# A change to a kernel

A Trainium2 kernel in raw Bass. Each change is traced through the code before it is run; then its result is given, and at the end why.

## The inputs

From the reference program:

~~~python
kernel_name = 'mk_adj_preln_d2_adj_r2_454f95'
~~~

The reference program's inputs, by name, type and shape:

~~~text
x: float32 [4096, 128]
adj: int32 [4096, 4096]
L0_gnn_Wq: float32 [128, 128]
L0_gnn_Wk: float32 [128, 128]
L0_gnn_Wv: float32 [128, 128]
L0_gnn_weightr: float32 [128, 128]
L0_gnn_weightd: float32 [128, 128]
L0_gnn_bias: float32 [128]
L1_gnn_weight: float32 [128, 128]
L1_gnn_weight_a1: float32 [128, 1]
L1_gnn_weight_a2: float32 [128, 1]
~~~

## The kernel

This version passes the check below. Parts that the changes do not touch are left out, as marked.

~~~python
from contextlib import ExitStack
import concourse.bass as bass
from concourse import mybir
from concourse.alu_op_type import AluOpType as ALU
F32 = mybir.dt.float32
F32R = mybir.dt.float32r
BF16 = mybir.dt.bfloat16
I32 = mybir.dt.int32
ACT = mybir.ActivationFunctionType
AX = mybir.AxisListType
P = 128
N = 4096
D = 128
HEADS = 2
DH = D // HEADS
CH = 512
NCH = N // CH
NT = N // P
TPC = CH // P
GROUPS = N // CH
UNITS = TPC * GROUPS
WIDE = 2 * CH
WIDES = N // WIDE
STAGES = 4
EPS = 1e-5
MASKED = -float(2 ** 53)
SCALE = float(DH) ** -0.5
FACTOR_STEPS = 5
SLOPE0 = 0.01
SLOPE1 = 0.2
LOWEST = -3.0e38
FIRST_UNIT, LAST_UNIT = 4, 29
TURN = LAST_UNIT + 2
FIRST_TOP, LAST_TOP = 3, 25
PROJECT = 4
AHEAD = 3
def spread(count, first, last, m):
    return [v for v in range(count) if first + v * (last - first + 1) // count == m]
def halves_at(m):
    return spread(HEADS * UNITS, FIRST_UNIT, LAST_UNIT, m)
def tops_at(m):
    return spread(TPC * WIDES, FIRST_TOP, LAST_TOP, m)
def need(engine, semaphore, value):
    if not isinstance(value, int) or value > 0:
        engine.wait_ge(semaphore, value)
def over_chunks(body):
    def run(engine):
        body(0, 0)
        with engine.Fori(0, (NCH - 2) // 2) as i:
            body(i * 2 + 1, 1)
            body(i * 2 + 2, 0)
        body(NCH - 1, (NCH - 1) % 2)
    return run
def build(nc, x, adj, wq, wk, wv, wo, bias, w1, a12, out):
    q_dram = nc.dram_tensor("q_scaled", (D, N), F32, kind="Internal").ap()
    f1_dram = nc.dram_tensor("f1", (NT, P), F32, kind="Internal").ap()
    x1_dram = nc.dram_tensor("x1", (P, NT, D), F32, kind="Internal").ap()
    mask_dram = nc.dram_tensor("mask", (NCH, P, TPC, N), BF16, kind="Internal").ap()
    with ExitStack() as keep:
        def sb(name, shape, dt, ctx=keep):
            return ctx.enter_context(nc.sbuf_tensor(name, shape, dt))
        shared = dict(
            values=sb("values", [P, NT, D], F32),
            mask=sb("mask_sb", [P, 2, TPC, N], BF16),
            ident=sb("ident", [P, P], F32),
            ident16=sb("ident16", [P, P], BF16),
            ident_r=sb("ident_r", [P, P], F32R),
            ones=sb("ones", [P, P], F32),
            stats=sb("stats", [P, NT, 6], F32),
            moments=sb("moments", [P, NT, 2], F32),
            rstd=sb("rstd", [P, NT], F32),
            std=sb("std", [P, NT], F32),
            newton=sb("newton", [P, NT], F32),
            probs=sb("probs", [P, 2, HEADS, CH], F32),
        )
        shared["nodes_ready"] = keep.enter_context(nc.semaphore("nodes_ready"))
        with ExitStack() as ctx:
            layer0(nc, ctx, shared, x, adj, wq, wk, wv, wo, bias, q_dram, mask_dram, x1_dram)
        with ExitStack() as ctx:
            layer1(nc, ctx, shared, w1, a12, mask_dram, x1_dram, f1_dram, out)
def aggregate(nc, T, tiles):
    for t in tiles:
        last = nc.vector.bn_aggr(T["moments"][:, t, :], T["stats"][:, t, :])
    return last
def norm_factors(nc, dve, T, tiles, part, chain, sqrt_done, var_ready):
    some = slice(tiles[0], tiles[-1] + 1)
    nc.vector.tensor_scalar(T["newton"][:, some], T["moments"][:, some, 1], EPS, None,
                            ALU.add).then_inc(var_ready, 1)
    dve.wait_ge(sqrt_done, part + 1)
    rstd, std, newton = T["rstd"][:, some], T["std"][:, some], T["newton"][:, some]
    chain(nc.vector.reciprocal(rstd, std))
    chain(nc.vector.tensor_tensor(std, rstd, rstd, ALU.mult))
    chain(nc.vector.tensor_tensor(std, std, newton, ALU.mult))
    chain(nc.vector.tensor_scalar(std, std, -0.5, 1.5, ALU.mult, ALU.add))
    chain(nc.vector.tensor_tensor(rstd, rstd, std, ALU.mult))
def chained(dve, semaphore):
    count = [0]
    def chain(instruction):
        count[0] += 1
        instruction.then_inc(semaphore, 1)
        dve.wait_ge(semaphore, count[0])
    return chain
def layer0(nc, ctx, T, x, adj, wq, wk, wv, wo, bias, q_dram, mask_dram, x1_dram):
    def sb(name, shape, dt):
        return ctx.enter_context(nc.sbuf_tensor(name, shape, dt))
    def sem(name):
        return ctx.enter_context(nc.semaphore("l0_" + name))
    values, mask, probs = T["values"], T["mask"], T["probs"]
    ident, ident16, ident_r, ones = T["ident"], T["ident16"], T["ident_r"], T["ones"]
    spare = mask[:, 1].rearrange("p t m -> p (t m)").bitcast(F32)
    nodes = spare[:, 0:NT * D].rearrange("p (t d) -> p t d", d=D)
    centred = spare[:, NT * D:NT * D + 2 * CH].rearrange("p (b n) -> p b n", b=2)
    ht = spare[:, NT * D + 2 * CH:NT * D + 4 * CH].rearrange("p (b n) -> p b n", b=2)
    k_split = [sb(f"k_split{h}", [P, N], F32R) for h in range(HEADS)]
    k_one = [sb(f"k_one{h}", [DH + 1, N], F32R) for h in range(HEADS)]
    q_high = [sb(f"q_high{h}", [P, 2, CH], F32R) for h in range(HEADS)]
    q_low = [sb(f"q_low{h}", [DH + 1, 2, CH], F32R) for h in range(HEADS)]
    q_raw = sb("q_raw", [P, HEADS, CH], F32)
    sums = sb("sums", [P, HEADS, CH], F32)
    staged = sb("staged", [P, STAGES, CH], I32)
    row_max = sb("row_max", [P, HEADS, TPC, GROUPS], F32)
    pause = sb("pause", [P, 1], F32)
    top = sb("top", [P, HEADS * TPC], F32)
    neg_max = sb("neg_max", [P, HEADS * TPC, DH + 1], F32R)
    w_k = sb("w_k", [P, HEADS, 2 * DH], F32)
    w_q = sb("w_q", [P, D], F32)
    w_v = sb("w_v", [P, D], F32)
    w_now = sb("w_now", [P, D], F32)
    bias_all = sb("bias_all", [P, D], F32)
    y = sb("y", [P, CH], F32)
    y_act = sb("y_act", [P, CH], F32)
    attended = sb("attended", [P, CH], F32)
    rden = sb("rden", [P, CH], F32)
    weighed = sb("weighed", [P, CH], F32)
    x_rows = sb("x_rows", [P, CH], F32)
    row_stats = sb("row_stats", [P, TPC, 6], F32)
    nodes1 = mask[:, 0].rearrange("p t m -> p (t m)").bitcast(F32)[:, 0:NT * D]
    scores = [ctx.enter_context(nc.psum_tensor(f"scores{b}", [P, HEADS, CH], F32)) for b in range(2)]
    rough = ctx.enter_context(nc.psum_tensor("rough", [P, HEADS, CH], F32))
    weighted = ctx.enter_context(nc.psum_tensor("weighted", [P, CH], F32))
    misc = ctx.enter_context(nc.psum_tensor("misc", [P, CH], F32))
    rough_banks = [rough[:, 0, :], rough[:, 1, :], misc[:]]
    ps_t = weighted
# ... lines 144 to 147 left out
    ident_made, consts = sem("ident"), sem("consts")
    stats_done, var_ready, sqrt_done, norm_chain = sem("stats"), sem("var"), sem("sqrt"), sem("chain")
    centred_ready, turned, ht_ready = sem("centred"), sem("turned"), sem("ht")
    projected, k_high_done, k_done, q_done, v_done = (
        sem("projected"), sem("k_high"), sem("k"), sem("q"), sem("v"))
    q_stored, q_raw_loaded = sem("q_stored"), sem("q_raw")
    q_high_done, q_low_done = sem("q_high"), sem("q_low")
    adj_loaded = [sem(f"adj{s}") for s in range(STAGES)]
    mask_done, mask_stored = sem("mask"), sem("mask_stored")
    pool_converted, dve_converted = sem("pool_converted"), sem("dve_converted")
    rough_done, rough_read = sem("rough"), sem("rough_read")
# ... lines 159 to 161 left out
    den_done, epilogue, out_done = sem("den"), sem("epilogue"), sem("out")
    attended_done, weighed_done, k_one_done = sem("attended"), sem("weighed"), sem("k_one")
    stats1_done = sem("stats1")
    x_rows_loaded, x1_stored = sem("x_rows"), sem("x1_stored")
    x_t = x.rearrange("(c p) d -> p c d", p=P)
    adj_t = adj.rearrange("(c p) m -> c p m", p=P)
    NORM_PARTS = [range(2 * TPC), range(2 * TPC, NT)]
    LAG = 2
    PER_GROUP = TPC * HEADS
    NEPI = 3
    with nc.Block() as block:
        @block.sync
        def _(sp):
            for k in range(NCH):
                sp.dma_start(nodes[:, k * TPC:(k + 1) * TPC, :],
                             x_t[:, k * TPC:(k + 1) * TPC, :]).then_inc(x_loaded[k], 16)
            sp.dma_start(bias_all[:], bias.partition_broadcast(P)).then_inc(b_loaded, 16)
            def load_adjacency(c, units=range(UNITS)):
                for u in units:
                    g, j = u // TPC, u % TPC
                    if not (isinstance(c, int) and c == 0):
                        sp.wait_ge(mask_done, c * UNITS + (u - STAGES + 1))
                    elif j < TPC - 1:
# ... lines 185 to 190 left out
            def load_q(c):
                need(sp, q_low_done, c * HEADS)
                for h in range(HEADS):
                    for twice in range(2):
                        sp.dma_start(q_raw[twice * DH:(twice + 1) * DH, h, :],
                                     q_dram[h * DH:(h + 1) * DH, bass.ts(c, CH)]).then_inc(q_raw_loaded, 16)
# ... lines 197 to 201 left out
            def chunk(c, par):
                more = not isinstance(c, int) or c + 1 < NCH
                if more:
                    load_q(c + 1)
                    load_adjacency(c + 1, range(STAGES))
                sp.wait_ge(mask_done, (c + 1) * UNITS)
                sp.dma_start(mask_dram[bass.ds(c, 1)].rearrange("o p t m -> (o p) t m"),
                             mask[:, par]).then_inc(mask_stored, 16)
                if more:
                    load_adjacency(c + 1, range(STAGES, UNITS))
                else:
                    sp.wait_ge(scores_done, c * NT)
                    sp.wait_ge(x1_stored, (NCH - 2) * 16)
                    before = (NCH - 2) * CH
                    sp.dma_start(nodes1[:, 0:before], x1_dram.rearrange("p t d -> p (t d)")[:, 0:before]
                                 ).then_inc(T["nodes_ready"], 16)
                if not isinstance(c, int) or c > 0:
                    store_x1(c - 1)
                load_x(c)
            def store_x1(e):
                sp.wait_ge(epilogue, (e + 2) * NEPI)
                sp.dma_start(x1_dram[:, bass.ds(e * TPC, TPC), :],
                             y[:].rearrange("p (t d) -> p t d", t=TPC)).then_inc(x1_stored, 16)
                if isinstance(e, int) and e >= NCH - 2:
                    sp.dma_start(nodes1[:, e * CH:(e + 1) * CH], y[:]).then_inc(T["nodes_ready"], 16)
            def load_x(e):
                need(sp, x1_stored, e * 16)
# ... lines 229 to 234 left out
            sp.wait_ge(x1_stored, 16 * NCH)
            sp.wait_ge(mask_stored, 16 * NCH)
        @block.gpsimd
        def _(pool):
            nc.gpsimd.memset(ident[:], 0.0).then_inc(ident_made, 1)
            pool.wait_ge(ident_made, 1)
            nc.gpsimd.affine_select(out=ident[:], in_=ident[:], compare_op=ALU.not_equal, fill=1.0,
                                    base=0, pattern=[[-1, P]], channel_multiplier=1).then_inc(ident_made, 1)
            pool.wait_ge(ident_made, 2)
            nc.gpsimd.tensor_copy(ident16[:], ident[:]).then_inc(ident_made, 1)
            pool.wait_ge(ident_made, 3)
            nc.gpsimd.tensor_copy(ident_r[:], ident[:]).then_inc(ident_made, 1)
            pool.wait_ge(ident_made, 4)
            for h in range(HEADS):
                nc.gpsimd.memset(k_one[h][DH:DH + 1, :].bitcast(F32), 1.0).then_inc(ident_made, 1)
                pool.wait_ge(ident_made, 5 + h)
            for g in range(GROUPS):
                for j in range(TPC - 1):
                    pool.wait_ge(adj_loaded[j], (g + 1) * 16)
                    need(pool, pool_converted, g * (TPC - 1) + j)
                    nc.gpsimd.tensor_scalar(mask[:, 0, j, g * CH:(g + 1) * CH], staged[:, j, :],
                                            0.0, MASKED, ALU.is_le, ALU.mult).then_inc(pool_converted, 1)
            pool.wait_ge(pool_converted, GROUPS * (TPC - 1))
            def chunk(c, par):
                for m in range(NT):
                    pool.wait_ge(exp_done, c * NT + (m + 1))
                    if m == 0:
                        need(pool, den_done, c)
                        nc.gpsimd.tensor_tensor(sums[:, 0, :], probs[:, 0, 0, :],
                                                ones[:, 0:1].broadcast_to([P, CH]), ALU.mult).then_inc(sum_done[0], 1)
                    else:
                        pool.wait_ge(sum_done[0], c * NT + m)
                        nc.gpsimd.tensor_tensor(sums[:, 0, :], sums[:, 0, :], probs[:, m % 2, 0, :],
                                                ALU.add).then_inc(sum_done[0], 1)
            over_chunks(chunk)(pool)
        @block.scalar
        def _(act):
            def round_q(c, par):
                act.wait_ge(q_raw_loaded, (c + 1) * 64)
                for h in range(HEADS):
                    nc.scalar.activation(q_high[h][:, par, :], q_raw[:, h, :],
                                         ACT.Copy).then_inc(q_high_done, 1)
            for h in range(HEADS):
                for twice in range(2):
                    act.dma_start(w_k[:, h, twice * DH:(twice + 1) * DH],
                                  wk[:, h * DH:(h + 1) * DH]).then_inc(w_loaded, 16)
            act.dma_start(w_q[:], wq).then_inc(w_loaded, 16)
            act.dma_start(w_v[:], wv).then_inc(w_loaded, 16)
            def root(part):
                tiles = NORM_PARTS[part]
                some = slice(tiles[0], tiles[-1] + 1)
                act.wait_ge(var_ready, part + 1)
                nc.scalar.activation(T["std"][:, some], T["newton"][:, some], ACT.Sqrt).then_inc(sqrt_done, 1)
            def relu_turned(k):
                act.wait_ge(turned, k + 1)
                need(act, projected, 4 * (k - 1))
                nc.scalar.activation(ht[:, k % 2, :], ps_t[:], ACT.Relu).then_inc(ht_ready, 1)
            root(0)
            relu_turned(0)
            for k in range(NCH):
                cols = slice(k * CH, (k + 1) * CH)
                for h in range(HEADS):
                    act.wait_ge(projected, 4 * k + h + 1)
                    nc.scalar.activation(k_split[h][:, cols], ps_k[h], ACT.Copy).then_inc(k_high_done, 1)
                    nc.scalar.activation(k_one[h][0:DH, cols], ps_k[h][0:DH, :],
                                         ACT.Copy).then_inc(k_one_done, 1)
                if k == 0:
                    root(1)
                act.wait_ge(projected, 4 * k + 3)
                need(act, q_stored, 16 * k)
                nc.scalar.activation(y[:], ps_q, ACT.Copy, scale=SCALE).then_inc(q_done, 1)
                act.wait_ge(q_done, k + 1)
                act.dma_start(q_dram[:, cols], y[:]).then_inc(q_stored, 16)
                if k + 1 < NCH:
# ... lines 309 to 314 left out
            def max_rows(c, par):
                act.wait_ge(max_turned, c + 1)
                for h in range(HEADS):
                    nc.scalar.activation(q_low[h][DH:DH + 1, par, :], rough[DH:DH + 1, h, :],
                                         ACT.Copy).then_inc(max_row, 1)
            max_rows(0, 0)
            def chunk(c, par):
                first = isinstance(c, int) and c == 0
                more = not isinstance(c, int) or c + 1 < NCH
                for m in range(NT):
                    s = c * NT + m
                    act.wait_ge(scores_done, s + 1)
                    need(act, pv_done, s - 1)
                    need(act, sum_done[0], s - 1)
                    need(act, sum_done[1], s - 1)
                    nc.scalar.activation(probs[:, m % 2], scores[m % 2][:], ACT.Exp).then_inc(exp_done, 1)
                    if m == 0 and not first:
                        act.wait_ge(pv_done, c * NT)
                        nc.scalar.activation(attended[:], weighted[:], ACT.Copy).then_inc(attended_done, 1)
                    if more and m == 1:
                        round_q(c + 1, 1 - par)
                    if more and m == TURN:
                        max_rows(c + 1, 1 - par)
            over_chunks(chunk)(act)
            act.wait_ge(pv_done, NCH * NT)
            nc.scalar.activation(attended[:], weighted[:], ACT.Copy).then_inc(attended_done, 1)
        @block.vector
        def _(dve):
            chain = chained(dve, norm_chain)
            nc.vector.memset(ones[:], 1.0).then_inc(consts, 1)
            nc.vector.memset(neg_max[:].bitcast(F32), 0.0).then_inc(consts, 1)
            def norm(part):
                tiles = NORM_PARTS[part]
                for t in tiles:
                    if t % TPC == 0:
                        dve.wait_ge(x_loaded[t // TPC], 16)
                    last = nc.vector.bn_stats(T["stats"][:, t, :], nodes[:, t, :])
                last.then_inc(stats_done, 1)
                dve.wait_ge(stats_done, 2 * part + 1)
                aggregate(nc, T, tiles).then_inc(stats_done, 1)
                dve.wait_ge(stats_done, 2 * part + 2)
                norm_factors(nc, dve, T, tiles, part, chain, sqrt_done, var_ready)
            def centre(k):
                need(dve, turned, k - 1)
                for j in range(TPC):
                    t = k * TPC + j
                    last = nc.vector.tensor_scalar(centred[:, k % 2, j * P:(j + 1) * P], nodes[:, t, :],
                                                   T["moments"][:, t, 0:1], T["rstd"][:, t:t + 1],
                                                   ALU.subtract, ALU.mult)
                last.then_inc(centred_ready, 1)
            def convert(c, par, u):
                g, j = u // TPC, u % TPC
                dve.wait_ge(adj_loaded[u % STAGES], (c * GROUPS + (g + 1)) * 16)
                nc.vector.tensor_scalar(mask[:, par, j, g * CH:(g + 1) * CH], staged[:, u % STAGES, :],
                                        0.0, MASKED, ALU.is_le, ALU.mult).then_inc(mask_done, 1)
            def tops(c, par, halves, m):
                summed = m == 0
                for v in halves:
# ... lines 373 to 376 left out
                    dve.wait_ge(rough_done, c * UNITS * HEADS + (v + 1))
                    if h == 0 and u + 1 < UNITS:
                        convert(c, par, u + 1)
                    elif not summed:
                        sum_head1(c - 1, m - 1)
                        summed = True
                    else:
                        nc.vector.memset(pause[:], 0.0)
                    bank = rough_banks[v % 3]
                    nc.vector.tensor_tensor_reduce(
                        out=bank, in0=bank, in1=mask[:, par, j, g * CH:(g + 1) * CH],
                        scale=1.0, scalar=LOWEST, op0=ALU.add, op1=ALU.max,
                        accum_out=row_max[:, h, j, g:g + 1]).then_inc(rough_read, 1)
                if not summed:
                    sum_head1(c - 1, m - 1)
            def maxima(c):
# ... lines 393 to 396 left out
                nc.vector.tensor_scalar(neg_max[:, :, DH], top[:], -1.0, None,
                                        ALU.mult).then_inc(max_done, 1)
            def lower_q(c, par):
                for h in range(HEADS):
                    dve.wait_ge(q_high_done, c * HEADS + (h + 1))
                    nc.vector.tensor_tensor(q_low[h][0:DH, par, :], q_raw[0:DH, h, :],
                                            q_high[h][0:DH, par, :].bitcast(F32),
                                            ALU.subtract).then_inc(q_low_done, 1)
            def convert_first(g):
                j = TPC - 1
                dve.wait_ge(adj_loaded[j], (g + 1) * 16)
                nc.vector.tensor_scalar(mask[:, 0, j, g * CH:(g + 1) * CH], staged[:, j, :],
                                        0.0, MASKED, ALU.is_le, ALU.mult).then_inc(dve_converted, 1)
            def top_first(v):
                u, h = v // HEADS, v % HEADS
# ... lines 412 to 426 left out
            for k in range(NCH + LAG):
# ... lines 428 to 430 left out
                for h in range(HEADS):
                    if k < NCH:
                        cols = slice(k * CH, (k + 1) * CH)
                        dve.wait_ge(k_high_done, HEADS * k + h + 1)
                        nc.vector.tensor_tensor(k_split[h][DH:P, cols], ps_k[h][DH:P, :],
                                                k_split[h][DH:P, cols].bitcast(F32),
                                                ALU.subtract).then_inc(k_done, 1)
                    for v in halves[2 + 2 * h:4 + 2 * h]:
                        top_first(v)
# ... lines 440 to 448 left out
            dve.wait_ge(dve_converted, GROUPS)
            nc.vector.memset(pause[:], 0.0).then_inc(mask_done, UNITS)
            dve.wait_ge(consts, 2)
            maxima(0)
            nc.vector.memset(y_act[:], 0.0).then_inc(epilogue, NEPI)
            def sum_head1(c, m):
                dve.wait_ge(exp_done, c * NT + (m + 1))
                if m == 0:
                    need(dve, den_done, c)
                    nc.vector.tensor_copy(sums[:, 1, :], probs[:, 0, 1, :]).then_inc(sum_done[1], 1)
                else:
                    dve.wait_ge(sum_done[1], c * NT + m)
                    nc.vector.tensor_tensor(sums[:, 1, :], sums[:, 1, :], probs[:, m % 2, 1, :],
                                            ALU.add).then_inc(sum_done[1], 1)
            def divide(e):
                dve.wait_ge(den_done, e + 1)
                nc.vector.reciprocal(rden[:], misc[:]).then_inc(weighed_done, 1)
                dve.wait_ge(attended_done, e + 1)
                dve.wait_ge(weighed_done, 2 * e + 1)
                nc.vector.tensor_tensor(weighed[:], attended[:], rden[:], ALU.mult).then_inc(weighed_done, 1)
            def finish(e):
                before = (e + 1) * NEPI
# ... lines 471 to 479 left out
                dve.wait_ge(epilogue, before + 2)
                nc.vector.tensor_tensor(y[:], x_rows[:], y_act[:], ALU.add).then_inc(epilogue, 1)
                dve.wait_ge(epilogue, before + NEPI)
                for j in range(TPC):
# ... lines 484 to 486 left out
                nc.vector.tensor_scalar(T["stats"][:, bass.ds(e * TPC, TPC), :], row_stats[:], 1.0, None,
                                        ALU.mult).then_inc(stats1_done, 1)
            def chunk(c, par):
                first = isinstance(c, int) and c == 0
                more = not isinstance(c, int) or c + 1 < NCH
                for m in range(NT):
                    halves = halves_at(m) if more else []
                    if m > 0 and not halves:
                        sum_head1(c, m - 1)
                    if m == 2 and not first:
                        divide(c - 1)
                    if m == PROJECT and not first:
                        finish(c - 1)
                    if more:
                        if m == FIRST_UNIT:
                            need(dve, mask_stored, c * 16)
                            convert(c + 1, 1 - par, 0)
                        if halves:
                            tops(c + 1, 1 - par, halves, m)
                        if m == LAST_UNIT + 1:
                            maxima(c + 1)
                            lower_q(c + 1, 1 - par)
                    elif m == 8:
                        dve.wait_ge(stats1_done, 2 * (NCH - 1))
                        aggregate(nc, T, range(NT - TPC))
                sum_head1(c, NT - 1)
            over_chunks(chunk)(dve)
            divide(NCH - 1)
            finish(NCH - 1)
        @block.tensor
        def _(pe):
# ... lines 518 to 521 left out
            def turn(k):
                pe.wait_ge(centred_ready, k + 1)
                need(pe, ht_ready, k)
                for j in range(TPC):
                    cols = slice(j * P, (j + 1) * P)
                    last = nc.tensor.transpose(ps_t[:, cols], centred[:, k % 2, cols], ident[:])
                last.then_inc(turned, 1)
            def rough_scores(c, par, v):
                u, h = v // HEADS, v % HEADS
# ... lines 531 to 628 left out
            def chunk(c, par):
                first = isinstance(c, int) and c == 0
                more = not isinstance(c, int) or c + 1 < NCH
                for m in range(NT):
                    score(c, par, m)
                    if more:
                        if m == FIRST_UNIT:
                            pe.wait_ge(q_high_done, (c + 2) * HEADS)
                        if m == TURN:
                            turn_maxima(c + 1)
                        for v in halves_at(m)[:1]:
                            if v == 2 and not first:
                                pe.wait_ge(epilogue, (c + 1) * NEPI)
                            rough_scores(c + 1, 1 - par, v)
                    if m == 0 and not first:
                        weigh(c - 1, NT - 1)
                    if m == 1 and not first:
                        denominators(c - 1)
                        pe.wait_ge(attended_done, c)
                    if m == PROJECT and not first:
                        project(c - 1)
                    if m > 0:
                        weigh(c, m - 1)
                    if more:
                        for v in halves_at(m)[1:]:
                            if v == 2 and not first:
                                pe.wait_ge(epilogue, (c + 1) * NEPI)
                            rough_scores(c + 1, 1 - par, v)
# ... lines 657 to 660 left out
def layer1(nc, ctx, T, w1, a12, mask_dram, x1_dram, f1_dram, out):
    def sb(name, shape, dt):
        return ctx.enter_context(nc.sbuf_tensor(name, shape, dt))
    def sem(name):
        return ctx.enter_context(nc.semaphore("l1_" + name))
    values, mask = T["values"], T["mask"]
    ident, ident16, ident_r, ones = T["ident"], T["ident16"], T["ident_r"], T["ones"]
    nodes = mask[:, 0].rearrange("p t m -> p (t m)").bitcast(F32)[:, 0:NT * D]
    nodes = nodes.rearrange("p (t d) -> p t d", d=D)
    x1_rows = sb("x1_rows", [P, CH], F32)
    centred = sb("centred", [P, NCH, CH], F32)
    ht = sb("ht", [P, 2, CH], F32)
    RING = 4
    probs = T["probs"][:].rearrange("p a b n -> p (a b) n")
    relu = sb("relu", [P, RING, CH], F32)
    w_hf = sb("w_hf", [P, D + 2], F32)
    w_ht = sb("w_ht", [P, D], F32)
# ... lines 678 to 697 left out
    scores = [ctx.enter_context(nc.psum_tensor(f"e{b}", [P, CH], F32)) for b in range(RING)]
    weighted = ctx.enter_context(nc.psum_tensor("weighted1", [P, CH], F32))
    misc = ctx.enter_context(nc.psum_tensor("misc1", [P, CH], F32))
    rows = ctx.enter_context(nc.psum_tensor("rows", [P, CH], F32))
    ps_f = ctx.enter_context(nc.psum_tensor("ps_f", [P, CH], F32))
# ... lines 703 to 706 left out
    f1_turned, f1_ready, f1_stored = sem("f1_turned"), sem("f1_ready"), sem("f1_stored")
    f1_loaded = [sem("f1_loaded0"), sem("f1_loaded1")]
    x1_loaded, stored = sem("x1"), sem("stored")
    w_loaded, consts, w_turned, w_copied, w_folded = (
        sem("w_loaded"), sem("consts"), sem("w_turned"), sem("w_copied"), sem("w_folded"))
    stats_done, var_ready, sqrt_done, norm_chain = sem("stats"), sem("var"), sem("sqrt"), sem("chain")
    centred_ready = [sem("centred0"), sem("centred1")]
    turned, ht_ready = sem("turned"), sem("ht")
    projected, h_done, f_done, all_done = sem("projected"), sem("h"), sem("f"), sem("all")
    f_scaled = sem("f_scaled")
    mask_loaded = [[sem(f"mask{par}{j}") for j in range(TPC)] for par in range(2)]
    top_done, shift_done, shift_turned, shift_copied = (
        sem("top"), sem("shift"), sem("shift_turned"), sem("shift_row"))
# ... lines 720 to 723 left out
    def mask_loads(c, par):
        return (c + (2 - par)) // 2 * 16
    NSH = 6
    NEPI = 2
    out_t = out.rearrange("(t p) d -> p t d", p=P)
    with nc.Block() as block:
        @block.sync
        def _(sp):
            sp.dma_start(w_hf[:, 0:D], w1).then_inc(w_loaded, 16)
            sp.dma_start(a_col[:], a12).then_inc(w_loaded, 16)
            def load_mask(c, par):
                need(sp, scores_done, (c - 1) * NT)
                for j in range(TPC):
                    sp.dma_start(mask[:, 1 - par, j, :], mask_dram[bass.ds(c, 1), :, j, :]
                                 .rearrange("o p m -> (o p) m")).then_inc(mask_loaded[par][j], 16)
            def load_f1(c, par):
                need(sp, relu_done, (c - 1) * NT)
                sp.dma_start(f1_now[:, par, :], f1_dram[bass.ds(c * TPC, TPC), :]
                             .rearrange("t p -> (t p)").partition_broadcast(P)).then_inc(f1_loaded[par], 16)
            def store(e):
                sp.wait_ge(epilogue, (e + 2) * NEPI)
                sp.dma_start(out_t[:, bass.ds(e * TPC, TPC), :],
                             result[:].rearrange("p (t d) -> p t d", t=TPC)).then_inc(stored, 16)
            def load_x1(e):
                need(sp, stored, e * 16)
                sp.dma_start(x1_rows[:].rearrange("p (t d) -> p t d", t=TPC),
                             x1_dram[:, bass.ds(e * TPC, TPC), :]).then_inc(x1_loaded, 16)
            load_mask(0, 0)
            sp.wait_ge(f1_ready, 1)
            sp.dma_start(f1_dram, f1_rows[:]).then_inc(f1_stored, 16)
            sp.wait_ge(f1_stored, 16)
            load_f1(0, 0)
            def chunk(c, par):
                first = isinstance(c, int) and c == 0
                more = not isinstance(c, int) or c + 1 < NCH
                if more:
                    if first:
                        for b in range(2):
                            sp.wait_ge(centred_ready[b], NCH // 2)
                    load_mask(c + 1, 1 - par)
                    load_f1(c + 1, 1 - par)
                if not first:
                    store(c - 1)
                load_x1(c)
            over_chunks(chunk)(sp)
            store(NCH - 1)
            sp.wait_ge(stored, 16 * NCH)
        @block.gpsimd
        def _(pool):
            nc.gpsimd.memset(ones_r[:].bitcast(F32), 1.0).then_inc(consts, 1)
            nc.gpsimd.memset(shift_row[:].bitcast(F32), 0.0).then_inc(consts, 1)
            nc.gpsimd.memset(result[:], 0.0).then_inc(epilogue, NEPI)
            pool.wait_ge(T["nodes_ready"], 48)
            pool.wait_ge(norm_chain, FACTOR_STEPS)
            for k in range(1, NCH, 2):
                for j in range(TPC):
                    t = k * TPC + j
                    last = nc.gpsimd.tensor_scalar(centred[:, k, j * P:(j + 1) * P], nodes[:, t, :],
                                                   T["moments"][:, t, 0:1], T["rstd"][:, t:t + 1],
                                                   ALU.subtract, ALU.mult)
                last.then_inc(centred_ready[k % 2], 1)
            def chunk(c, par):
                for m in range(NT):
                    pool.wait_ge(exp_done, c * NT + (m + 1))
                    if m == 0:
                        need(pool, den_done, c)
                        nc.gpsimd.tensor_tensor(sums[:], probs[:, 0, :],
                                                ones[:, 0:1].broadcast_to([P, CH]), ALU.mult).then_inc(sum_done, 1)
                    else:
                        pool.wait_ge(sum_done, c * NT + m)
                        nc.gpsimd.tensor_tensor(sums[:], sums[:], probs[:, m % RING, :],
                                                ALU.add).then_inc(sum_done, 1)
            over_chunks(chunk)(pool)
        @block.scalar
        def _(act):
            act.wait_ge(var_ready, 1)
            nc.scalar.activation(T["std"][:], T["newton"][:], ACT.Sqrt).then_inc(sqrt_done, 1)
            def relu_turned(k):
                act.wait_ge(turned, k + 1)
                need(act, projected, 2 * (k - 1))
                nc.scalar.activation(ht[:, k % 2, :], ps_t[k % 2][:], ACT.Relu).then_inc(ht_ready, 1)
            relu_turned(0)
            for k in range(NCH):
                cols = slice(k * CH, (k + 1) * CH)
                if k + 1 < NCH:
                    relu_turned(k + 1)
                act.wait_ge(projected, 2 * k + 1)
                nc.scalar.activation(f2_all[:, cols], ps_f2[k % 2][:], ACT.Copy).then_inc(all_done, 1)
                act.wait_ge(projected, 2 * k + 2)
                for pair in range(2):
                    tiles = slice(k * TPC + 2 * pair, k * TPC + 2 * pair + 2)
                    last = nc.scalar.activation(values[:, tiles, :], ps_hf[k % 2][pair][:, :, 0:D], ACT.Copy)
                last.then_inc(h_done, 1)
            def copy_shift(c, par):
                act.wait_ge(shift_turned, c + 1)
                nc.scalar.activation(shift_row[0:2, par, :], rows[0:2, :], ACT.Copy).then_inc(shift_copied, 1)
            act.wait_ge(consts, 2)
            act.wait_ge(f_scaled, 3)
            def relu_of(c, par, m):
                if m == 0:
                    act.wait_ge(f1_loaded[par], mask_loads(c, par))
                need(act, arg_done, c * NT + (m - RING + 1))
                nc.scalar.activation(relu[:, m % RING, :], f1_now[:, par, :], ACT.Relu,
                                     bias=f2_relu[:, m:m + 1], scale=1.0 - SLOPE1).then_inc(relu_done, 1)
            def exp_of(c, m):
                s = c * NT + m
                act.wait_ge(arg_done, s + 1)
                need(act, pv_done, s - RING + 1)
                need(act, sum_done, s - RING + 1)
                nc.scalar.activation(probs[:, m % RING, :], arg[:, m % RING, :], ACT.Exp,
                                     bias=f2_exp[:, m:m + 1]).then_inc(exp_done, 1)
            for m in range(AHEAD):
                relu_of(0, 0, m)
            copy_shift(0, 0)
            def chunk(c, par):
                first = isinstance(c, int) and c == 0
                more = not isinstance(c, int) or c + 1 < NCH
                for m in range(NT):
                    if m + AHEAD < NT:
                        relu_of(c, par, m + AHEAD)
                    elif more:
                        relu_of(c + 1, 1 - par, m + AHEAD - NT)
                    if more and m == LAST_TOP + 2:
                        copy_shift(c + 1, 1 - par)
                    exp_of(c, m)
                    if m == 0 and not first:
                        act.wait_ge(pv_done, c * NT)
                        nc.scalar.activation(attended[:], weighted[:], ACT.Copy).then_inc(attended_done, 1)
            over_chunks(chunk)(act)
            act.wait_ge(pv_done, NCH * NT)
            nc.scalar.activation(attended[:], weighted[:], ACT.Copy).then_inc(attended_done, 1)
        @block.vector
        def _(dve):
            chain = chained(dve, norm_chain)
            aggregate(nc, T, range(NT - TPC, NT)).then_inc(stats_done, 1)
            dve.wait_ge(stats_done, 1)
            norm_factors(nc, dve, T, range(NT), 0, chain, sqrt_done, var_ready)
            dve.wait_ge(T["nodes_ready"], 48)
            def centre(k):
                for j in range(TPC):
                    t = k * TPC + j
                    last = nc.vector.tensor_scalar(centred[:, k, j * P:(j + 1) * P], nodes[:, t, :],
                                                   T["moments"][:, t, 0:1], T["rstd"][:, t:t + 1],
                                                   ALU.subtract, ALU.mult)
                last.then_inc(centred_ready[0], 1)
            centre(0)
            centre(2)
            dve.wait_ge(w_turned, 1)
            nc.vector.tensor_copy(w_ht[:], rows[:, 0:P]).then_inc(w_copied, 1)
            dve.wait_ge(w_turned, 2)
            nc.vector.tensor_copy(w_hf[:, D:D + 2], ps_f[:, 0:2]).then_inc(w_copied, 1)
            dve.wait_ge(w_copied, 2)
            nc.vector.tensor_scalar(w_f2all[:], ones[:], w_hf[:, D + 1:D + 2], None,
                                    ALU.mult).then_inc(w_folded, 1)
            def top_waits(c, par, units, first):
                for u in units:
# ... lines 880 to 883 left out
            def top_of(c, par, u, slot):
                j, g = u // WIDES, u % WIDES
                nc.vector.tensor_tensor_reduce(
                    out=junk[:, slot % 4, :], in0=f2_all[:, g * WIDE:(g + 1) * WIDE],
                    in1=mask[:, 1 - par, j, g * WIDE:(g + 1) * WIDE],
                    scale=1.0, scalar=LOWEST, op0=ALU.add, op1=ALU.max,
                    accum_out=row_max[:, j, g:g + 1]).then_inc(top_done, 1)
            centre(4)
            centre(6)
            def tops_first(g, tiles):
                dve.wait_ge(all_done, (g + 1) * (WIDE // CH))
                for j in tiles:
                    top_waits(0, 0, [j * WIDES + g], g * TPC + j)
                    top_of(0, 0, j * WIDES + g, g * TPC + j)
            for k in range(NCH):
                dve.wait_ge(h_done, k + 1)
                for pair in range(2):
                    tiles = slice(k * TPC + 2 * pair, k * TPC + 2 * pair + 2)
                    last = nc.vector.tensor_copy(f_col[:, tiles, :], ps_hf[k % 2][pair][:, :, D:D + 2])
                last.then_inc(f_done, 1)
                if k > 1:
                    tops_first(k // 2 - 1, range(TPC // 2) if k % 2 == 0 else range(TPC // 2, TPC))
            dve.wait_ge(f_done, NCH)
            nc.vector.tensor_scalar(f2_relu[:], f_col[:, :, 1], 1.0 - SLOPE1, None, ALU.mult).then_inc(f_scaled, 1)
            nc.vector.tensor_scalar(f2_exp[:], f_col[:, :, 1], SLOPE1, None, ALU.mult).then_inc(f_scaled, 1)
            nc.vector.tensor_scalar(f1_slope[:], f_col[:, :, 0], SLOPE1, None, ALU.mult).then_inc(f_scaled, 1)
            dve.wait_ge(f1_turned, 1)
            nc.vector.tensor_copy(f1_rows[:], rows[0:NT, 0:P]).then_inc(f1_ready, 1)
            tops_first(WIDES - 1, range(TPC))
            dve.wait_ge(f_scaled, 3)
            def shift_of(c):
                steps = [0]
                def step(instruction):
                    steps[0] += 1
                    instruction.then_inc(shift_done, 1)
                    dve.wait_ge(shift_done, c * NSH + steps[0])
# ... lines 920 to 928 left out
                nc.vector.tensor_tensor(shift[:, :, 1], tops[:, 0, :], shift[:, :, 0].bitcast(F32),
                                        ALU.subtract).then_inc(shift_done, 1)
            shift_of(0)
            def finish(e):
# ... lines 933 to 943 left out
            def chunk(c, par):
                first = isinstance(c, int) and c == 0
                more = not isinstance(c, int) or c + 1 < NCH
                for m in range(NT):
                    if m == 6 and not first:
                        finish(c - 1)
                    tops = tops_at(m) if more else []
                    dve.wait_ge(relu_done, c * NT + (m + 1))
                    dve.wait_ge(scores_done, c * NT + (m + 1))
                    top_waits(c + 1, 1 - par, tops, tops[0] if tops else 0)
                    need(dve, exp_done, c * NT + (m - RING + 1))
                    nc.vector.tensor_tensor(arg[:, m % RING, :], scores[m % RING][:], relu[:, m % RING, :],
                                            ALU.add).then_inc(arg_done, 1)
                    for u in tops:
                        top_of(c + 1, 1 - par, u, u)
                    if more and m == LAST_TOP + 1:
                        shift_of(c + 1)
            over_chunks(chunk)(dve)
            finish(NCH - 1)
        @block.tensor
        def _(pe):
            pe.wait_ge(w_loaded, 32)
            nc.tensor.transpose(rows[:, 0:P], w_hf[:, 0:D], ident[:]).then_inc(w_turned, 1)
            pe.wait_ge(w_copied, 1)
            nc.tensor.matmul(ps_f[:, 0:2], w_ht[:], a_col[:], start=True, stop=True).then_inc(w_turned, 1)
            pe.wait_ge(w_folded, 1)
            def turn(k):
                pe.wait_ge(centred_ready[k % 2], k // 2 + 1)
                need(pe, ht_ready, k - 1)
                for j in range(TPC):
                    cols = slice(j * P, (j + 1) * P)
                    last = nc.tensor.transpose(ps_t[k % 2][:, cols], centred[:, k, cols], ident[:])
                last.then_inc(turned, 1)
            turn(0)
            for k in range(NCH):
# ... lines 979 to 1013 left out
            def weigh(c, m):
                pe.wait_ge(exp_done, c * NT + (m + 1))
                nc.tensor.matmul(weighted[:], values[:, m, :], probs[:, m % RING, :], start=(m == 0),
                                 stop=(m == NT - 1)).then_inc(pv_done, 1)
# ... lines 1018 to 1032 left out
            def chunk(c, par):
                first = isinstance(c, int) and c == 0
                more = not isinstance(c, int) or c + 1 < NCH
                for m in range(NT):
                    if m + AHEAD < NT:
                        score(c, par, m + AHEAD)
                    elif more:
                        score(c + 1, 1 - par, m + AHEAD - NT)
                    if more and m == LAST_TOP + 2:
                        turn_shift(c + 1)
                    if m == 0 and not first:
                        weigh(c - 1, NT - 1)
                    if m == 1 and not first:
                        denominators(c - 1)
                        pe.wait_ge(attended_done, c)
                    if m > 0:
                        weigh(c, m - 1)
                    if m == 2 and not first:
                        turn_out(c - 1)
# ... lines 1052 to 1056 left out
def kernel(x, adj, L0_gnn_Wq, L0_gnn_Wk, L0_gnn_Wv, L0_gnn_weightr, L0_gnn_weightd, L0_gnn_bias,
# ... lines 1058 to 1069 left out
    args = [nc.dram_tensor(n, a.shape, mybir.dt.from_np(a.dtype), kind="ExternalInput").ap()
            for n, a in arrays.items()]
    out = nc.dram_tensor("out", (N, D), F32, kind="ExternalOutput").ap()
# ... lines 1073 to 1076 left out
~~~

## The check

Each version is built for the chip and then run in the instruction-level simulator with its race detector on. The run must end, and the outputs must be finite and agree with the reference within bounds. A version can fail by a data race, a semaphore race, a deadlock, NaN or inf, wrong values, a read of memory that it has not written, or a refusal by the build. The simulator fills memory that was never written with NaN and refuses most reads of bytes that still belong to an earlier tile.

## Change 1, to the kernel above

~~~diff
--- before.py
+++ after.py
@@ -25,11 +25,10 @@
 EPS = 1e-5
 MASKED = -float(2 ** 53)
 SCALE = float(DH) ** -0.5
-FACTOR_STEPS = 5
 SLOPE0 = 0.01
 SLOPE1 = 0.2
 LOWEST = -3.0e38
-FIRST_UNIT, LAST_UNIT = 4, 29
+FIRST_UNIT, LAST_UNIT = 5, 29
 TURN = LAST_UNIT + 2
 FIRST_TOP, LAST_TOP = 3, 25
 PROJECT = 4
@@ -73,6 +72,9 @@
             newton=sb("newton", [P, NT], F32),
             probs=sb("probs", [P, 2, HEADS, CH], F32),
         )
+        place = shared["mask"][:, 0].rearrange("p t m -> p (t m)").bitcast(F32)
+        shared["nodes"] = place[:, 0:NT * D]
+        shared["centred"] = place[:, NT * D:2 * NT * D].rearrange("p (k n) -> p k n", k=NCH)
         shared["nodes_ready"] = keep.enter_context(nc.semaphore("nodes_ready"))
         with ExitStack() as ctx:
             layer0(nc, ctx, shared, x, adj, wq, wk, wv, wo, bias, q_dram, mask_dram, x1_dram)
@@ -81,6 +83,12 @@
 def aggregate(nc, T, tiles):
     for t in tiles:
         last = nc.vector.bn_aggr(T["moments"][:, t, :], T["stats"][:, t, :])
+    return last
+def centre_chunk(nc, T, k):
+    for t in range(k * TPC, (k + 1) * TPC):
+        last = nc.vector.tensor_scalar(T["centred"][:, k, (t % TPC) * P:(t % TPC + 1) * P],
+                                       T["nodes"][:, t * D:(t + 1) * D], T["moments"][:, t, 0:1],
+                                       T["rstd"][:, t:t + 1], ALU.subtract, ALU.mult)
     return last
 def norm_factors(nc, dve, T, tiles, part, chain, sqrt_done, var_ready):
     some = slice(tiles[0], tiles[-1] + 1)
@@ -119,7 +127,7 @@
     sums = sb("sums", [P, HEADS, CH], F32)
     staged = sb("staged", [P, STAGES, CH], I32)
     row_max = sb("row_max", [P, HEADS, TPC, GROUPS], F32)
-    pause = sb("pause", [P, 1], F32)
+    pause = sb("pause", [P, 8], F32)
     top = sb("top", [P, HEADS * TPC], F32)
     neg_max = sb("neg_max", [P, HEADS * TPC, DH + 1], F32R)
     w_k = sb("w_k", [P, HEADS, 2 * DH], F32)
@@ -129,12 +137,12 @@
     bias_all = sb("bias_all", [P, D], F32)
     y = sb("y", [P, CH], F32)
     y_act = sb("y_act", [P, CH], F32)
+    weighed = y_act
     attended = sb("attended", [P, CH], F32)
     rden = sb("rden", [P, CH], F32)
-    weighed = sb("weighed", [P, CH], F32)
     x_rows = sb("x_rows", [P, CH], F32)
     row_stats = sb("row_stats", [P, TPC, 6], F32)
-    nodes1 = mask[:, 0].rearrange("p t m -> p (t m)").bitcast(F32)[:, 0:NT * D]
+    nodes1 = T["nodes"]
     scores = [ctx.enter_context(nc.psum_tensor(f"scores{b}", [P, HEADS, CH], F32)) for b in range(2)]
     rough = ctx.enter_context(nc.psum_tensor("rough", [P, HEADS, CH], F32))
     weighted = ctx.enter_context(nc.psum_tensor("weighted", [P, CH], F32))
@@ -166,6 +174,7 @@
     x_t = x.rearrange("(c p) d -> p c d", p=P)
     adj_t = adj.rearrange("(c p) m -> c p m", p=P)
     NORM_PARTS = [range(2 * TPC), range(2 * TPC, NT)]
+    LAYER1_PART = range(NT - TPC)
     LAG = 2
     PER_GROUP = TPC * HEADS
     NEPI = 3
@@ -280,8 +289,7 @@
                                   wk[:, h * DH:(h + 1) * DH]).then_inc(w_loaded, 16)
             act.dma_start(w_q[:], wq).then_inc(w_loaded, 16)
             act.dma_start(w_v[:], wv).then_inc(w_loaded, 16)
-            def root(part):
-                tiles = NORM_PARTS[part]
+            def root(part, tiles):
                 some = slice(tiles[0], tiles[-1] + 1)
                 act.wait_ge(var_ready, part + 1)
                 nc.scalar.activation(T["std"][:, some], T["newton"][:, some], ACT.Sqrt).then_inc(sqrt_done, 1)
@@ -289,7 +297,7 @@
                 act.wait_ge(turned, k + 1)
                 need(act, projected, 4 * (k - 1))
                 nc.scalar.activation(ht[:, k % 2, :], ps_t[:], ACT.Relu).then_inc(ht_ready, 1)
-            root(0)
+            root(0, NORM_PARTS[0])
             relu_turned(0)
             for k in range(NCH):
                 cols = slice(k * CH, (k + 1) * CH)
@@ -299,7 +307,7 @@
                     nc.scalar.activation(k_one[h][0:DH, cols], ps_k[h][0:DH, :],
                                          ACT.Copy).then_inc(k_one_done, 1)
                 if k == 0:
-                    root(1)
+                    root(1, NORM_PARTS[1])
                 act.wait_ge(projected, 4 * k + 3)
                 need(act, q_stored, 16 * k)
                 nc.scalar.activation(y[:], ps_q, ACT.Copy, scale=SCALE).then_inc(q_done, 1)
@@ -333,6 +341,8 @@
                         nc.scalar.activation(attended[:], weighted[:], ACT.Copy).then_inc(attended_done, 1)
                     if more and m == 1:
                         round_q(c + 1, 1 - par)
+                    if not more and m == 8:
+                        root(len(NORM_PARTS), LAYER1_PART)
                     if more and m == TURN:
                         max_rows(c + 1, 1 - par)
             over_chunks(chunk)(act)
@@ -381,7 +391,7 @@
                         sum_head1(c - 1, m - 1)
                         summed = True
                     else:
-                        nc.vector.memset(pause[:], 0.0)
+                        nc.vector.memset(pause[:, v % 8:v % 8 + 1], 0.0)
                     bank = rough_banks[v % 3]
                     nc.vector.tensor_tensor_reduce(
                         out=bank, in0=bank, in1=mask[:, par, j, g * CH:(g + 1) * CH],
@@ -508,7 +518,13 @@
                             lower_q(c + 1, 1 - par)
                     elif m == 8:
                         dve.wait_ge(stats1_done, 2 * (NCH - 1))
-                        aggregate(nc, T, range(NT - TPC))
+                        aggregate(nc, T, LAYER1_PART).then_inc(stats_done, 1)
+                        dve.wait_ge(stats_done, 2 * len(NORM_PARTS) + 1)
+                        norm_factors(nc, dve, T, LAYER1_PART, len(NORM_PARTS), chain, sqrt_done, var_ready)
+                        dve.wait_ge(T["nodes_ready"], 32)
+                        dve.wait_ge(mask_stored, (NCH - 1) * 16)
+                    elif m > 8 and m % 3 == 0 and m // 3 - 3 < NCH - 1:
+                        centre_chunk(nc, T, m // 3 - 3)
                 sum_head1(c, NT - 1)
             over_chunks(chunk)(dve)
             divide(NCH - 1)
@@ -665,10 +681,8 @@
         return ctx.enter_context(nc.semaphore("l1_" + name))
     values, mask = T["values"], T["mask"]
     ident, ident16, ident_r, ones = T["ident"], T["ident16"], T["ident_r"], T["ones"]
-    nodes = mask[:, 0].rearrange("p t m -> p (t m)").bitcast(F32)[:, 0:NT * D]
-    nodes = nodes.rearrange("p (t d) -> p t d", d=D)
     x1_rows = sb("x1_rows", [P, CH], F32)
-    centred = sb("centred", [P, NCH, CH], F32)
+    centred = T["centred"]
     ht = sb("ht", [P, 2, CH], F32)
     RING = 4
     probs = T["probs"][:].rearrange("p a b n -> p (a b) n")
@@ -710,7 +724,7 @@
     w_loaded, consts, w_turned, w_copied, w_folded = (
         sem("w_loaded"), sem("consts"), sem("w_turned"), sem("w_copied"), sem("w_folded"))
     stats_done, var_ready, sqrt_done, norm_chain = sem("stats"), sem("var"), sem("sqrt"), sem("chain")
-    centred_ready = [sem("centred0"), sem("centred1")]
+    centred_ready = sem("centred")
     turned, ht_ready = sem("turned"), sem("ht")
     projected, h_done, f_done, all_done = sem("projected"), sem("h"), sem("f"), sem("all")
     f_scaled = sem("f_scaled")
@@ -758,8 +772,7 @@
                 more = not isinstance(c, int) or c + 1 < NCH
                 if more:
                     if first:
-                        for b in range(2):
-                            sp.wait_ge(centred_ready[b], NCH // 2)
+                        sp.wait_ge(turned, NCH)
                     load_mask(c + 1, 1 - par)
                     load_f1(c + 1, 1 - par)
                 if not first:
@@ -773,15 +786,6 @@
             nc.gpsimd.memset(ones_r[:].bitcast(F32), 1.0).then_inc(consts, 1)
             nc.gpsimd.memset(shift_row[:].bitcast(F32), 0.0).then_inc(consts, 1)
             nc.gpsimd.memset(result[:], 0.0).then_inc(epilogue, NEPI)
-            pool.wait_ge(T["nodes_ready"], 48)
-            pool.wait_ge(norm_chain, FACTOR_STEPS)
-            for k in range(1, NCH, 2):
-                for j in range(TPC):
-                    t = k * TPC + j
-                    last = nc.gpsimd.tensor_scalar(centred[:, k, j * P:(j + 1) * P], nodes[:, t, :],
-                                                   T["moments"][:, t, 0:1], T["rstd"][:, t:t + 1],
-                                                   ALU.subtract, ALU.mult)
-                last.then_inc(centred_ready[k % 2], 1)
             def chunk(c, par):
                 for m in range(NT):
                     pool.wait_ge(exp_done, c * NT + (m + 1))
@@ -797,7 +801,7 @@
         @block.scalar
         def _(act):
             act.wait_ge(var_ready, 1)
-            nc.scalar.activation(T["std"][:], T["newton"][:], ACT.Sqrt).then_inc(sqrt_done, 1)
+            nc.scalar.activation(T["std"][:, NT - TPC:], T["newton"][:, NT - TPC:], ACT.Sqrt).then_inc(sqrt_done, 1)
             def relu_turned(k):
                 act.wait_ge(turned, k + 1)
                 need(act, projected, 2 * (k - 1))
@@ -857,17 +861,9 @@
             chain = chained(dve, norm_chain)
             aggregate(nc, T, range(NT - TPC, NT)).then_inc(stats_done, 1)
             dve.wait_ge(stats_done, 1)
-            norm_factors(nc, dve, T, range(NT), 0, chain, sqrt_done, var_ready)
+            norm_factors(nc, dve, T, range(NT - TPC, NT), 0, chain, sqrt_done, var_ready)
             dve.wait_ge(T["nodes_ready"], 48)
-            def centre(k):
-                for j in range(TPC):
-                    t = k * TPC + j
-                    last = nc.vector.tensor_scalar(centred[:, k, j * P:(j + 1) * P], nodes[:, t, :],
-                                                   T["moments"][:, t, 0:1], T["rstd"][:, t:t + 1],
-                                                   ALU.subtract, ALU.mult)
-                last.then_inc(centred_ready[0], 1)
-            centre(0)
-            centre(2)
+            centre_chunk(nc, T, NCH - 1).then_inc(centred_ready, 1)
             dve.wait_ge(w_turned, 1)
             nc.vector.tensor_copy(w_ht[:], rows[:, 0:P]).then_inc(w_copied, 1)
             dve.wait_ge(w_turned, 2)
@@ -888,8 +884,6 @@
                     in1=mask[:, 1 - par, j, g * WIDE:(g + 1) * WIDE],
                     scale=1.0, scalar=LOWEST, op0=ALU.add, op1=ALU.max,
                     accum_out=row_max[:, j, g:g + 1]).then_inc(top_done, 1)
-            centre(4)
-            centre(6)
             def tops_first(g, tiles):
                 dve.wait_ge(all_done, (g + 1) * (WIDE // CH))
                 for j in tiles:
@@ -968,7 +962,8 @@
             nc.tensor.matmul(ps_f[:, 0:2], w_ht[:], a_col[:], start=True, stop=True).then_inc(w_turned, 1)
             pe.wait_ge(w_folded, 1)
             def turn(k):
-                pe.wait_ge(centred_ready[k % 2], k // 2 + 1)
+                if k == NCH - 1:
+                    pe.wait_ge(centred_ready, 1)
                 need(pe, ht_ready, k - 1)
                 for j in range(TPC):
                     cols = slice(j * P, (j + 1) * P)
~~~

### Trace

1. Diff in order.
 - `FACTOR_STEPS` goes; `FIRST_UNIT` 4 to 5.
 - `shared["nodes"]` and `shared["centred"]` become fp32 views of `mask[:, 0]`.
 - `aggregate` is followed by a new `centre_chunk`.
 - `pause` grows to `[P, 8]`; `weighed` becomes `y_act`; `nodes1` becomes `T["nodes"]`.
 - `LAYER1_PART = range(28)`; `root` takes its tiles; ACT runs a third `root` in the last chunk at m = 8.
 - DVE's last chunk gains `norm_factors`, waits on `nodes_ready` and `mask_stored`, and seven `centre_chunk` calls.
 - Layer 1: the Pool centring and DVE's `centre` go; `centred_ready` becomes one semaphore; SP waits `turned`; Sqrt covers tiles 28 to 31; `turn` waits `centred_ready` only for k = 7.

2. Shapes. `mask[:, 0]` is 4 × 4096 bf16 = 32768 bytes = 8192 fp32. `nodes` takes 0 to 4095 and `centred` 4096 to 8191 as `[P, 8, 512]`. The fit is exact. `aggregate` keeps a `return last`, so its new `.then_inc` has an instruction. Layer 0 drops 2048 bytes and adds 28; layer 1 drops 16 KiB.

3. `FIRST_UNIT = 5`. `spread(64, 5, 29, m)` is 5 + v·25//64. v = 0, 1, 2 fall at m = 5; v = 3, 4, 5 at m = 6; v = 62, 63 at m = 29. Does v = 2 in `misc` still follow the epilogue? PE waits `epilogue, (c + 1) * NEPI`, which `finish(c - 1)` meets at DVE m = 4, needing PE's `project` at its m = 4. Both precede m = 5, so no cycle. At DVE m = 4 `halves` is empty, so `sum_head1(c, 3)` comes from the plain branch; at m = 5 `tops` supplies `sum_head1(c, 4)`. Every m is summed once. The last rough half still lands before `maxima` at m = 30. The bodies of `rough_scores` and `finish` are partly left out.

4. `pause[:, v % 8:v % 8 + 1]` is a `[P, 1]` write of a buffer nobody reads in the printed lines; the full memset that raises `mask_done` still covers the tensor. Nothing depends on its contents.

5. `weighed = y_act`. Can a live value be overwritten? `divide(e)` writes it and raises `weighed_done` to 2e+2; PE's projection reads it; `finish(e)` forms `y_act` out of that projection, so its write follows PE's read. `finish(e)` then reads `y_act` into `y`, raises `epilogue` and waits `before + NEPI`. Only afterwards can `divide(e + 1)` write on the same engine. The startup memset of `y_act` raises `epilogue` to 3, PE's `denominators(0)` waits for that before it raises `den_done`, and `divide(0)` waits `den_done` before it writes. The exact lines in `finish` are left out, yet the data flow forces projection before activation.

6. Last chunk, c = 7, DVE at m = 8. `stats1_done` 14 = 2 · 7 is met by `finish(0)` to `finish(6)`. `stats_done` stood at 4 after two parts; the new increment makes 5, and the wait is 2·2 + 1 = 5. `norm_factors` raises `var_ready` from 2 to 3; `root(2)` waits 3 and raises `sqrt_done` to 3; DVE waits 3. The `chain` counter continues from 10 to 15 in the same closure, and this branch is traced once, outside the Fori. Each dependent DVE read is behind a wait, as the skill's Vector page demands for same-engine read-after-write.

7. Can ACT and DVE hold each other there? ACT reaches `root` after issuing exp m = 8, which needs `sum_done[1]` ≥ 231, the sum for m = 6. DVE has already issued the sum for m = 7 before waiting `sqrt_done`. `pv_done` ≥ 231 is `weigh(7, 6)`, which rests on exp 6. ACT waits `var_ready` 3, which DVE raises without needing exp 9. No cycle.

8. `nodes_ready` ≥ 32. SP's first DMA (chunks 0 to 5) gives 16, and `store_x1(6)` gives 16 more after epilogue 24, reached by `finish(6)` at m = 4. The third DMA needs epilogue 27 from `finish(7)`, after the DVE wait, so it cannot supply increments. Value 32 therefore means both landed, and tiles 0 to 27 are present.

9. New writes to `mask[:, 0]` upper half. Prior readers outside DVE: PE scores of chunk 6, closed because SP waits `scores_done` 224 before the DMA behind `nodes_ready`; and the mask store of chunk 6, behind `mask_stored` ≥ 112. Could store 7's increments help fill that count? SP issues store 7 once `mask_done` reaches 256, and SP has no wait on `mask_stored` before it. The skill's DMA page warns that a later DMA's increments can fill such a count. However, the store-6 read was issued roughly one chunk earlier, and DVE's existing `need(dve, mask_stored, c * 16)` relates to store c in precisely the same way at each c up to 6. This stays a small residual possibility rather than a finding. Chunk 7 itself uses `mask[:, 1]`, untouched.

10. Centring trips: m = 9 gives k = 0, m = 18 gives k = 3, m = 27 gives k = 6; m = 30 would give 7 and is excluded. Layer 1 does k = 7 after `nodes_ready` 48. All eight are written. `rstd` and `moments` for tiles 0 to 27 are chained before, and layer 1's factors touch only 28 to 31, matching ACT's `NT - TPC:` slice.

11. Does PE's `turn(0)` in layer 1 see layer 0's `centred`? These writes carry no increment, but later DVE sums do, up to `sum_done[1]` 256, followed by `finish(7)`'s `epilogue` chain that SP waits for, and then the block ends. DVE is in order, so k = 6 at m = 27 is complete before those increments. `denominators` is partly left out, but it needs the last sums.

12. Removed waits. SP now waits `turned` 8 before `load_mask(1, 1)` overwrites `mask[:, 0]`. `turned` counts only `turn(k)`; the eighth follows `centred_ready` and hence DVE's last read of `nodes`. `load_mask(0, 0)` writes `mask[:, 1]`. `turn(7)` waits a semaphore that DVE raises before its `w_turned` waits, so no cycle. Pool loses only waits belonging to its removed reads.

13. Freed `y` and the third nodes DMA: `y` sits past roughly 100 KiB into layer 0's area, and layer 1's area shrinks, so an overlap becomes less likely, not more.

14. Forecast: no certain fault emerges. The riskiest access is the `centred` write over `mask[:, 0]` in the last chunk, closed by `dve.wait_ge(mask_stored, (NCH - 1) * 16)` with `nodes_ready` 32; the mixed count of step 9 is the leading residual. A pass is expected.

Verdict before the run: it passes the check (chance of passing: 84 in 100).

### Result

The version passed the check.

## Why change 1 passed

A near version was refused by the build:

~~~text
AssertionError: ran out of SBUF while allocating tensor w_now (dt.float32[128, 128]); need 512B, have 384B (base=228960, top=229344)
  line 1067, in kernel: build(nc, *args, out)
  line 79, in build: layer0(nc, ctx, shared, x, adj, wq, wk, wv, wo, bias, q_dram, mask_dram, x1_dram)
  line 135, in layer0: w_now = sb("w_now", [P, D], F32)
  line 112, in sb: return ctx.enter_context(nc.sbuf_tensor(name, shape, dt))
~~~

From that version to this one (the hunks that bear on the fault; 4 others are left out):

~~~diff
--- before.py
+++ after.py
@@ -72,7 +71,9 @@
             std=sb("std", [P, NT], F32),
             newton=sb("newton", [P, NT], F32),
-            centred=sb("centred1", [P, NCH, CH], F32),
             probs=sb("probs", [P, 2, HEADS, CH], F32),
         )
+        place = shared["mask"][:, 0].rearrange("p t m -> p (t m)").bitcast(F32)
+        shared["nodes"] = place[:, 0:NT * D]
+        shared["centred"] = place[:, NT * D:2 * NT * D].rearrange("p (k n) -> p k n", k=NCH)
         shared["nodes_ready"] = keep.enter_context(nc.semaphore("nodes_ready"))
         with ExitStack() as ctx:
@@ -137,10 +138,10 @@
     y = sb("y", [P, CH], F32)
     y_act = sb("y_act", [P, CH], F32)
+    weighed = y_act
     attended = sb("attended", [P, CH], F32)
     rden = sb("rden", [P, CH], F32)
-    weighed = sb("weighed", [P, CH], F32)
     x_rows = sb("x_rows", [P, CH], F32)
     row_stats = sb("row_stats", [P, TPC, 6], F32)
-    nodes1 = mask[:, 0].rearrange("p t m -> p (t m)").bitcast(F32)[:, 0:NT * D]
+    nodes1 = T["nodes"]
     scores = [ctx.enter_context(nc.psum_tensor(f"scores{b}", [P, HEADS, CH], F32)) for b in range(2)]
     rough = ctx.enter_context(nc.psum_tensor("rough", [P, HEADS, CH], F32))
@@ -522,6 +523,7 @@
                         norm_factors(nc, dve, T, LAYER1_PART, len(NORM_PARTS), chain, sqrt_done, var_ready)
                         dve.wait_ge(T["nodes_ready"], 32)
+                        dve.wait_ge(mask_stored, (NCH - 1) * 16)
                     elif m > 8 and m % 3 == 0 and m // 3 - 3 < NCH - 1:
-                        centre_chunk(nc, T, nodes1, m // 3 - 3)
+                        centre_chunk(nc, T, m // 3 - 3)
                 sum_head1(c, NT - 1)
             over_chunks(chunk)(dve)
@@ -772,5 +773,5 @@
                 if more:
                     if first:
-                        sp.wait_ge(centred_ready, 1)
+                        sp.wait_ge(turned, NCH)
                     load_mask(c + 1, 1 - par)
                     load_f1(c + 1, 1 - par)
~~~

The tightest place is SBUF. The change makes layer 0 centre for layer 1, so `centred` must exist while layer 0's buffers are live. The near version gave it its own shared tensor, `centred=sb("centred1", [P, NCH, CH], F32)`: 8 × 512 × 4 = 16384 bytes per partition. The build then stopped at `w_now`, needing 512 bytes with 384 left. By the printed shapes, `w_now` through `row_stats` needed 13408 bytes, 13024 more than there were.

Here `shared["centred"]` is a view of the upper half of `mask[:, 0]` and allocates nothing. The 16384 bytes returned cover the shortfall by themselves; `weighed = y_act` returns 2048 more. By that count, padding aside, 5408 bytes stay free.

The view brings hazards that the near version lacked. Mask store 6 reads those bytes, and `dve.wait_ge(mask_stored, (NCH - 1) * 16)` now stands before the first `centre_chunk`. In layer 1, `load_mask(1, 1)` overwrites them, so SP waits `turned` 8, after PE's last transpose of `centred`, where the near version needed only `centred_ready`. Versions without these two waits: not run.

The deciding rule, 229344 as the allocator's top, comes from the message. The simulator's pass settles nothing about the chip.

The trace in hindsight. Step 2 decided it: the exact fit in `mask[:, 0]`. Step 2 closed space by noting that both layers shrink; it did not remark that a separate shared `centred` would not fit. Step 9 left open whether store 7's increments could help `mask_stored` reach 112 early; the race detector reported nothing in this run, which does not settle it for a chip, and its remark that store 6 was issued about a chunk earlier is a timing guess. Steps 3, 5 and 11 rested partly on left-out lines of `rough_scores`, `finish` and `denominators`.

To carry over. When a buffer of a later layer is made live during an earlier one, add its bytes to the earlier layer's total; if it is laid over another buffer instead, check what orders that buffer's last readers before the first write, and what orders the view's own last reader before the next overwrite.
